# A change to a kernel

A Trainium2 kernel in Tile. Each change is traced through the code before it is run; then its result is given, and at the end why.

## The inputs

From the reference program:

~~~python
kernel_name = 'mk_decoder_preln_d4_seqx_r4_38baa7'
~~~

The reference program's inputs, by name, type and shape:

~~~text
x: float32 [16, 128, 256]
ctx_768: float32 [16, 128, 192]
L0_attn_Wq: float32 [256, 256]
L0_attn_bq: float32 [256]
L0_attn_Wk: float32 [256, 256]
L0_attn_bk: float32 [256]
L0_attn_Wv: float32 [256, 256]
L0_attn_bv: float32 [256]
L0_attn_Wo: float32 [256, 256]
L0_attn_bo: float32 [256]
L0_xattn_Wq: float32 [256, 256]
L0_xattn_bq: float32 [256]
L0_xattn_Wk: float32 [192, 256]
L0_xattn_bk: float32 [256]
L0_xattn_Wv: float32 [192, 256]
L0_xattn_bv: float32 [256]
L0_xattn_Wo: float32 [256, 256]
L0_xattn_bo: float32 [256]
L0_xattn_ln_gamma: float32 [256]
L0_xattn_ln_beta: float32 [256]
L0_ffn_Wr: float32 [256, 32]
L0_ffn_br: float32 [32]
L0_ffn_Wg_s: float32 [256, 128]
L0_ffn_bg_s: float32 [128]
L0_ffn_Wu_s: float32 [256, 128]
L0_ffn_bu_s: float32 [128]
L0_ffn_Wd_s: float32 [128, 256]
L0_ffn_bd_s: float32 [256]
L0_ffn_Wg: float32 [32, 256, 128]
L0_ffn_bg: float32 [32, 128]
L0_ffn_Wu: float32 [32, 256, 128]
L0_ffn_bu: float32 [32, 128]
L0_ffn_Wd: float32 [32, 128, 256]
L0_ffn_bd: float32 [32, 256]
L1_attn_W_q: float32 [256, 256]
L1_attn_W_k: float32 [256, 256]
L1_attn_W_v: float32 [256, 256]
L1_attn_W_o: float32 [256, 256]
L1_attn_centers: float32 [16, 64, 16]
L1_attn_log_scales: float32 [16, 64]
L1_attn_amplitudes: float32 [16, 64]
L1_xattn_Wq: float32 [256, 1024]
L1_xattn_Wk: float32 [192, 1024]
L1_xattn_Wv: float32 [192, 1024]
L1_xattn_Wo: float32 [1024, 256]
L1_xattn_bo: float32 [256]
L1_ffn_w_gate: float32 [1024, 256]
L1_ffn_w_up: float32 [1024, 256]
L1_ffn_w_down: float32 [256, 1024]
L2_attn_norm_w: float32 [256]
L2_attn_out_w_blk: float32 [256, 512]
L2_attn_out_b_blk: float32 [256]
L2_attn_f_in_w: float32 [1288, 256]
L2_attn_f_conv_w: float32 [768, 4]
L2_attn_f_conv_b: float32 [768]
L2_attn_f_dt_bias: float32 [8]
L2_attn_f_A_log: float32 [8]
L2_attn_f_D: float32 [8]
L2_attn_f_gnorm_w: float32 [512]
L2_attn_f_out_w: float32 [256, 512]
L2_attn_b_in_w: float32 [1288, 256]
L2_attn_b_conv_w: float32 [768, 4]
L2_attn_b_conv_b: float32 [768]
L2_attn_b_dt_bias: float32 [8]
L2_attn_b_A_log: float32 [8]
L2_attn_b_D: float32 [8]
L2_attn_b_gnorm_w: float32 [512]
L2_attn_b_out_w: float32 [256, 512]
L2_xattn_Wq: float32 [256, 512]
L2_xattn_Wk: float32 [192, 512]
L2_xattn_Wv: float32 [192, 512]
L2_xattn_Wout: float32 [512, 256]
L2_xattn_bout: float32 [256]
L2_ffn_Wg: float32 [256, 8]
L2_ffn_W1: float32 [8, 256, 512]
L2_ffn_W2: float32 [8, 512, 256]
L3_attn_proj_w: float32 [256, 256]
L3_attn_proj_b: float32 [256]
L3_attn_wq: float32 [16, 16, 16]
L3_attn_wk: float32 [16, 16, 16]
L3_xattn_Wq: float32 [256, 512]
L3_xattn_Wk: float32 [192, 512]
L3_xattn_Wv: float32 [192, 512]
L3_xattn_Wo: float32 [512, 256]
L3_xattn_bo: float32 [256]
L3_ffn_W_fc: float32 [1024, 256]
L3_ffn_b_fc: float32 [1024]
L3_ffn_A_fc: float32 [16, 256]
L3_ffn_B_fc: float32 [1024, 16]
L3_ffn_W_proj: float32 [256, 1024]
L3_ffn_b_proj: float32 [256]
L3_ffn_A_proj: float32 [16, 1024]
L3_ffn_B_proj: float32 [256, 16]
~~~

## The kernel

This version passes the check below. Parts that the changes do not touch are left out, as marked.

~~~python
import inspect
from contextlib import ExitStack
import concourse.bass as bass
import concourse.tile as tile
from concourse import bass_isa, mybir
from concourse.masks import make_identity
from concourse._compat import with_exitstack
F = mybir.dt.float32
BF = mybir.dt.bfloat16
U32 = mybir.dt.uint32
AF = mybir.ActivationFunctionType
ALU = mybir.AluOpType
AX = mybir.AxisListType
PSUM = bass.MemoryType.PSUM
P = 128
B = 16
T = B * P
DM = 256
DC = 192
NG = 4
GB = B // NG
GT = GB * P
# ... lines 23 to 25 left out
class Decoder:
# ... lines 27 to 31 left out
        self.wp = pool("weights", 1)
        self.hp = pool("hidden", 1)
# ... lines 34 to 46 left out
        self.ident = const.tile([P, P], F, tag="ident", name="ident")
# ... lines 48 to 52 left out
        self.eps = const.tile([P, 1], F, tag="eps", name="eps")
        nc.gpsimd.memset(self.eps, EPS)
        self.tri = {}
        for name, step, mult in (("up", 1, -1), ("low", -1, 1)):
# ... lines 57 to 70 left out
        self.bc = const.tile([P, a["bcast"].shape[1]], F, tag="bcast", name="bcast")
# ... lines 72 to 76 left out
        self.ps = self.psum.enter_context(self.tc.tile_pool(name="psum", bufs=1, space=PSUM))
    def close_psum(self):
        self.psum.close()
    def b1(self, name="b1"):
        return self.ps.tile([P, 512], F, tag="b1", name=name, bufs=4)
    def b2(self, name="b2"):
        return self.ps.tile([P, 1024], F, tag="b2", name=name, bufs=2)
    def small(self, shape, name, dt=F, bufs=None):
        return self.sm.tile(shape, dt, tag=f"{name}_{'x'.join(map(str, shape))}", name=name, bufs=bufs)
    def evac(self, out, in_):
        self.flip ^= 1
        if self.flip:
            self.nc.vector.tensor_copy(out, in_)
        else:
            self.nc.scalar.copy(out, in_)
    def slot(self, shape, name):
        return self.wp.tile(shape, F, tag="w8", name=name, bufs=7)
    def load_into(self, dst, key):
        src = self.a[key]
        rows = src.shape[0]
# ... lines 97 to 101 left out
        rows, n = self.a[key].shape
# ... lines 103 to 110 left out
    def row(self, key):
        r = self.wp.tile([1, DM], F, tag="row", name=key, bufs=6)
        self.nc.sync.dma_start(out=r, in_=self.a[key])
        return r
# ... lines 115 to 124 left out
    def mm(self, out, pairs, bias=None):
        n = len(pairs)
        for i, (lhsT, rhs) in enumerate(pairs):
            self.nc.tensor.matmul(out, lhsT, rhs, start=i == 0, stop=i == n - 1 and bias is None)
        if bias is not None:
            self.nc.tensor.matmul(out, self.ones[0:1, 0 : out.shape[0]], bias, start=False, stop=True)
# ... lines 131 to 134 left out
    def transpose_group(self, src, dst, width=DM, shift=None):
# ... lines 136 to 143 left out
    def rsqrt(self, out, in_, scale=1.0):
        self.nc.scalar.activation(out, in_, AF.Sqrt, bias=self.eps[:, 0:1], scale=scale)
        self.nc.vector.reciprocal(out, out)
    def norm_tokens(self, src, dst, engine=None):
        nc = self.nc
        st = self.small([P, GB, 6], "bnst")
        mv = self.small([P, GB, 2], "bnmv")
        rs = self.small([P, GB], "rstd")
# ... lines 152 to 159 left out
    def layernorm(self, g, engine=None):
# ... lines 161 to 164 left out
        hT = self.hp.tile([P, 2, GT], F, tag="hT", name="hT", bufs=5)
        self.transpose_group(h, hT, shift=shift)
# ... lines 167 to 178 left out
        po = self.b1("proj")[:, 0:DM]
# ... lines 180 to 190 left out
    def pinned(self, *a, **k):
        self.tc.keep_in_program_order(self.nc.tensor.matmul(*a, **k))
    def pinned_transpose(self, out, in_):
        self.tc.keep_in_program_order(self.nc.tensor.transpose(out, in_, self.ident))
    def values32(self, wk, pairs, bias, products=None):
# ... lines 196 to 199 left out
        ps = self.b1("v")[:, 0:DM]
# ... lines 201 to 209 left out
        for ps in tiles:
# ... lines 211 to 253 left out
        for i, st in enumerate(tiles):
# ... lines 255 to 267 left out
        ps = self.b1("o16")
# ... lines 269 to 281 left out
        ps = self.b1("o16t")
        for n in range(4):
            self.pinned_transpose(ps[:, n * P : (n + 1) * P], o[:, n * P : (n + 1) * P])
        po = ps.rearrange("p (h d) -> p h d", h=16)
# ... lines 286 to 292 left out
        ps = self.b1("ctr")[:, 0:DM]
# ... lines 294 to 298 left out
        ps = self.b1("proj")[:, 0:DM]
# ... lines 300 to 310 left out
        whole = not inspect.isgeneratorfunction(prologue)
# ... lines 312 to 350 left out
    def normalize(self, c, po, heads, d, eps=None):
# ... lines 352 to 421 left out
        rows, qps, norms = {}, [], {}
        def stats(gs):
            n = len(gs)
            bs = self.small([P, GB, 6], "bnst")
            mv = self.small([P, n, GB, 2], "l1mv")
            rs = self.small([P, n, GB], "l1rs")
            for i, g in enumerate(gs):
                for t in range(GB):
                    nc.vector.bn_stats(bs[:, t, :], self.x[g][:, t, :])
                    nc.vector.bn_aggr(mv[:, i, t, :], bs[:, t, :])
            self.rsqrt(rs, mv[:, :, :, 1])
            for i, g in enumerate(gs):
                rows[g] = mv[:, i], rs[:, i]
        def products(out, pairs):
            for i, (l, r) in enumerate(pairs):
                self.pinned(out, l, r, start=i == 0, stop=i == len(pairs) - 1)
# ... lines 438 to 449 left out
                sq = self.hp.tile([P, 2, GT], F, tag="hT", name="ksq", bufs=5)
                hT = self.hp.tile([P, 2, GT], F, tag="hT", name="hT", bufs=5)
# ... lines 452 to 462 left out
                def turned():
                    for k in range(2):
                        ps = self.b1("tr")
                        for t in range(GB):
                            self.pinned_transpose(ps[:, T4(t)], h[:, t, k * P : (k + 1) * P])
                        self.evac(hT[:, k, :], ps)
# ... lines 469 to 570 left out
        st = self.small([P, GB, 6], "bnst")
        mv = self.small([P, GB, 2], "bnmv")
        rs = self.small([P, GB], "rstd")
# ... lines 574 to 587 left out
        hT = self.hp.tile([P, 2, GT], F, tag="hT", name="hT", bufs=5)
# ... lines 589 to 596 left out
        E, K = 32, 8
# ... lines 598 to 670 left out
                gs = wk.tile([P, GT], F, tag="gs", name="gs", bufs=3)
# ... lines 672 to 674 left out
            def second(e, g, gs):
                pd = self.b2("down").rearrange("p (t d) -> p t d", t=GB)
                for t in range(GB):
                    self.pinned(pd[:, t, :], gs[:, t * P : (t + 1) * P], ws[e][:, 2, :], start=True, stop=True)
                if e < 0:
                    nc.vector.tensor_tensor(self.x[g], self.x[g], pd, ALU.add)
                    return
                for t in range(GB):
                    o = (g * GB + t) * E + e
                    xt = self.x[g][:, t, :]
                    nc.vector.scalar_tensor_tensor(xt, pd[:, t, :], w_all[:, o : o + 1], xt, ALU.mult, ALU.add)
# ... lines 686 to 712 left out
        S = lambda t: slice(t * P, (t + 1) * P)
        R = lambda j: slice(32 * j, 32 * j + 32)
# ... lines 715 to 734 left out
            def products(out, pairs):
                for i, (l, r) in enumerate(pairs):
                    self.pinned(out, l, r, start=i == 0, stop=i == len(pairs) - 1)
# ... lines 738 to 750 left out
                hT = self.hp.tile([P, 2, GT], F, tag="hT", name="hT", bufs=5)
# ... lines 752 to 914 left out
    def xattn64(self, H, names, bias, tag, begin=None):
# ... lines 916 to 920 left out
        R = lambda j: slice(64 * j, 64 * j + 64)
        S = lambda t: slice(t * P, (t + 1) * P)
        units = [(g, n, t) for g in range(NG) for n in range(H // 8) for t in range(GB)]
        with self.tc.tile_pool(name=tag, bufs=1) as wk:
# ... lines 925 to 930 left out
                kb = self.hp.tile([P, 4, GT], BF, tag="hT", name="kb", bufs=5)
# ... lines 932 to 977 left out
            def scores(s, t):
                st = self.b2("st64").rearrange("p (j i q) -> p j i q", j=2, i=4)
# ... lines 980 to 992 left out
            pick = wk.tile([P, 2, 32], F, tag="pick", name="pick")
# ... lines 994 to 998 left out
            nc.gpsimd.affine_select(
                out=spread.rearrange("p i j d -> p (i j) d"),
                in_=self.ones[:, 0:64].unsqueeze(1).to_broadcast([P, 8, 64]),
                pattern=[[-32, 4], [-1, 2], [0, 64]],
                compare_op=ALU.is_equal,
                fill=0.0,
                base=0,
                channel_multiplier=1,
            )
            def sums(e):
                ps = self.b1("d64")[:, 0:P]
                for j in range(2):
                    for i in range(4):
                        self.pinned(ps[32 * i : 32 * i + 32, :], pick[:, j, :], e[:, j, i, :], start=j == 0, stop=j == 1)
                r = wk.tile([P, P], F, tag="r64", name="r64", bufs=2)
                nc.vector.reciprocal(r, ps)
                return r
            def values(v, e, r):
                po, ps = self.b1("o64"), self.b1("rb64")
                for i in range(4):
                    for j in range(2):
                        self.pinned(po[R(j), S(i)], v[:, 2 * i + j, :], e[:, j, i, :], start=i == 0, stop=i == 3)
                for i in range(4):
                    self.pinned(
                        ps[:, S(i)], spread[:, i].rearrange("p j d -> p (j d)"), r, start=i == 0, stop=i == 3
                    )
                rb = wk.tile([P, 512], F, tag="rb64", name="rb64", bufs=2)
                nc.scalar.copy(rb, ps)
                cT = wk.tile([P, 512], F, tag="cT", name="cT", bufs=2)
                nc.vector.tensor_tensor(cT, po, rb, ALU.mult)
                return cT
            def project(g, n, t, cT):
                ps = self.b1("proj")[:, 0:DM]
                for i in range(4):
                    self.pinned(ps, cT[:, S(i)], wo[:, 4 * n + i, :], start=i == 0, stop=i == 3)
                self.add_x(g, t, ps)
            state = {0: prologue(0, 0)}
            nm = maxima(state[0], 0)
# ... lines 1037 to 1042 stand in the diff
                    t = units[m][2]
                    st = scores(state[m // GB], t)
                if 0 < m <= N:
                    k = m - 1
                    cTs[k] = values(state[k // GB][4][units[k][2]], es.pop(k), r)
                if m < N:
# ... lines 1049 to 1055 stand in the diff
                for work in beside.get(m, ()):
                    work()
    def l1_xattn(self):
        self.xattn64(16, [f"L1_xattn_{n}" for n in ("Wq", "Wk", "Wv", "Wo")], "L1_xattn_bo", "l1x", self.l1_ffn_begin)
    def scale8(self, src, unit, name):
        nc = self.nc
        nc.vector.tensor_reduce(unit, src, AX.X, ALU.max, apply_absolute_value=True)
        nc.vector.tensor_scalar(unit, unit, 1e-5, 1.0 / 127.0, ALU.max, ALU.mult)
        q = self.small([P, src.shape[1]], name)
        nc.vector.reciprocal(q, unit)
        return q
    def l1_ffn_begin(self):
        nc = self.nc
        ws = [self.load(f"L1_ffn_{n}") for n in ("w_gate", "w_up", "w_down")]
        flats = [w.rearrange("p c n -> p (c n)") for w in ws]
        vals = self.wp.tile([P, 12], F, tag="l1f", name="l1f")
        mean, part, wsc = vals[:, 0:3], vals[:, 3:6], vals[:, 6:9]
        both = [vals[:, 9:10], vals[:, 10:11]]
        for t, v in zip(both, (MAGIC, -MAGIC)):
            nc.gpsimd.memset(t, v)
        st = {"mean": mean, "up": both[0], "down": both[1], "sg": {}, "hT": []}
        self.l1f = st
# ... lines 1078 to 1100 left out
        hs = {}
        def stats(gs):
            n = len(gs)
            bs = self.small([P, GB, 6], "bnst")
            mv = self.small([P, n, GB, 2], "l1mv")
            rs = self.small([P, n, GB], "l1rs")
            for i, g in enumerate(gs):
                for t in range(GB):
                    nc.vector.bn_stats(bs[:, t, :], self.x[g][:, t, :])
                    nc.vector.bn_aggr(mv[:, i, t, :], bs[:, t, :])
            self.rsqrt(rs, mv[:, :, :, 1])
            for i, g in enumerate(gs):
                hs[g] = mv[:, i], rs[:, i]
        def rows(g):
            mv, rs = hs[g]
            h = self.hp.tile([P, GB, DM], F, tag="h", name="h", bufs=2)
            for t in range(GB):
                nc.vector.tensor_scalar(
                    h[:, t, :], self.x[g][:, t, :], mv[:, t, 0:1], rs[:, t : t + 1], ALU.subtract, ALU.mult
                )
            ds = self.small([P, GB], "l1ds")
            q = self.scale8(h, ds, "l1q")
            for t in range(GB):
                nc.vector.tensor_scalar(h[:, t, :], h[:, t, :], q[:, t : t + 1], MAGIC, ALU.mult, ALU.add)
            sg = self.small([P, 2, GB], "l1sg")
            for i in range(2):
                nc.vector.tensor_scalar(sg[:, i, :], ds, mean[:, i : i + 1], None, ALU.mult)
            st["sg"][g] = sg
            hs[g] = h
        def turn(g):
            if g % 2 == 0:
                st["hT"].append(self.hp.tile([P, 2, 2, GT], BF, tag="hT", name="hTb", bufs=5))
# ... lines 1133 to 1136 left out
                nc.vector.tensor_scalar(st["hT"][g // 2][:, g % 2, k, :], ps, -MAGIC, None, ALU.add)
        st["last"] = [lambda: stats([3]), lambda: rows(3), lambda: turn(3)]
        at = lambda f, *a: lambda: f(*a)
# ... lines 1140 to 1157 left out
        wg, wu, wd = f["w"]
# ... lines 1159 to 1177 left out
                nc.gpsimd.tensor_scalar(dy, dy, f["mean"][:, 2:3], None, ALU.mult)
                return dy, q
            def turned(y):
                yT = wk.tile([P, 8, P], BF, tag="yT", name="yT", bufs=3)
                for n in range(2):
                    ps = self.b1("ytr")
                    for k in range(4):
                        o = (4 * n + k) * P
                        self.pinned_transpose(ps[:, k * P : (k + 1) * P], y[:, 0, o : o + P])
                    nc.scalar.activation(
                        yT[:, 4 * n : 4 * n + 4, :].rearrange("p c n -> p (c n)"), ps, AF.Identity, bias=f["down"]
                    )
                return yT
# ... lines 1191 to 1212 left out
    def l2_attn(self):
        nc = self.nc
        CH, NH = 768, 8
# ... lines 1216 to 1224 left out
        S = lambda t: slice(t * P, (t + 1) * P)
        R = lambda j: slice(32 * j, 32 * j + 32)
        with self.tc.tile_pool(name="l2a", bufs=1) as wk:
# ... lines 1228 to 1239 left out
            each = wk.tile([P, NH], F, tag="each", name="each")
# ... lines 1241 to 1245 left out
            da = self.hp.tile([P, 2, B, 32], F, tag="hT", name="da", bufs=5)
# ... lines 1247 to 1277 left out
                hT = self.hp.tile([P, 2, GT], F, tag="hT", name="hT", bufs=5)
# ... lines 1279 to 1357 left out
            def products(u):
                ps = self.b1("cb")
                for t in range(GB):
                    self.pinned(ps[:, S(t)], u.xs[:, 4, S(t)], u.xs[:, 5, S(t)], start=True, stop=True)
                u.cb = wk.tile([P, GB, P], F, tag="cbm", name="cbm", bufs=2)
                copy(u.cb.rearrange("p t n -> p (t n)"), ps)
# ... lines 1364 to 1434 left out
            def project(u, t):
                ps = self.b1("proj")[:, 0:DM]
                for c in range(4):
                    self.pinned(ps, u.z[:, c, S(t)], pw[:, u.i, c, :], start=c == 0, stop=c == 3)
                return ps
# ... lines 1440 to 1507 left out
            last, ys = None, None
            for m in range(M):
                after = Unit(m + 1) if m + 1 < M else None
                ws = decays(u, 0)
# ... lines 1512 to 1514 left out
                xt = by_token(u, 0)
# ... lines 1516 to 1521 left out
                po = []
                if last:
                    mean = length(last)
# ... lines 1525 to 1527 left out
                    po = [project(last, t) for t in range(2)]
# ... lines 1529 to 1533 left out
                ys = outputs(u, 0, ws, xd)
# ... lines 1535 to 1542 left out
                ws = decays(u, 1)
                xt = by_token(u, 1)
# ... lines 1545 to 1548 left out
                if after:
                    next(cs)
                    channel(after, 1)
                    gate(after, 0)
                    silu(after, 4)
                    channel(after, 2)
                    gate(after, 1)
# ... lines 1556 to 1558 left out
                    gate(after, 2)
                    silu(after, 1)
                    silu(after, 2)
                    gate(after, 3)
                    silu(after, 3)
                ys = outputs(u, 1, ws, xd)
                last, u = u, after
            gated(last, 1, ys)
            squares(last, 1)
            po = [project(last, t) for t in range(2)]
            mean = length(last)
            next(mean)
            next(mean)
            for t in range(GB):
                add(last, t, po[t] if t < 2 else project(last, t))
    def l2_xattn(self):
        self.xattn64(8, [f"L2_xattn_{n}" for n in ("Wq", "Wk", "Wv", "Wout")], "L2_xattn_bout", "l2x", self.l2_ffn_begin)
# ... lines 1576 to 1656 stand in the diff
            number = tile_([1, NB], "number", I32)
            nc.gpsimd.iota(number, pattern=[[1, NB]], base=0, channel_multiplier=0)
            numberf = tile_([1, NB], "numberf")
            nc.gpsimd.tensor_copy(numberf, number)
            run = [tile_([P, 8 + B, E], f"run{i}", BF) for i in range(2)]
            for r in run:
                nc.gpsimd.memset(r[:, 0:8, :], 0.0)
# ... lines 1664 to 1739 stand in the diff
            nc.vector.scalar_tensor_tensor(flat(score), flat(sel), -1.0, flat(score), ALU.add, ALU.add)
            nc.vector.tensor_reduce(m, score, AX.X, ALU.max)
            nc.vector.tensor_scalar(m, m, 0.0, 2.0, ALU.is_ge, ALU.mult)
            nc.vector.tensor_tensor(other, p3, bcast(m), ALU.subtract)
            nc.vector.tensor_tensor(score, score, other, ALU.max)
            gate = tile_([P, B], "gate")
            nc.vector.tensor_reduce(gate, score, AX.X, ALU.max)
            nc.vector.tensor_tensor(score, score, bcast(gate), ALU.is_equal)
            nc.vector.tensor_tensor(score, score, over_t(eight), ALU.mult)
# ... lines 1749 to 1755 stand in the diff
            nc.vector.tensor_scalar(nb, nb, -MAGIC, None, ALU.add)
            own = self.small([P, E], "own8")
            nc.vector.tensor_copy(own, nb)
            for i, k in enumerate((1, 2, 4)):
                src, dst = ends[i % 2], ends[1 - i % 2]
                nc.vector.tensor_tensor(dst[:, 4:], src[:, 4:], src[:, 4 - k : 4 + E - k], ALU.add)
            end = ends[1][:, 4:]
# ... lines 1763 to 1773 stand in the diff
                end[0:1, :].unsqueeze(1).to_broadcast([1, NB, E]),
                numberf.unsqueeze(2).to_broadcast([1, NB, E]),
                ALU.is_le,
            )
            eb = tile_([1, NB], "eb")
            nc.vector.tensor_reduce(eb, done, AX.X, ALU.add)
# ... lines 1780 to 1812 stand in the diff
                    self.pinned_transpose(ps[:, k * P : (k + 1) * P], hbs[-(-b // 4)][:, (b - 1) % 4 if b else 0, k * P : (k + 1) * P])
                hTs[b] = wk.tile([P, 2, P], F, tag="hTs", name="hTs", bufs=3)
                nc.vector.tensor_copy(hTs[b].rearrange("p c n -> p (c n)"), ps)
            def first_product(b):
                ps = self.b1("h1")
                hT = hTs.pop(b)
                for k in range(2):
                    self.pinned(ps, hT[:, k, :], ws[b][0][:, k, :], start=k == 0, stop=k == 1)
                y = wk.tile([P, 512], F, tag="y", name="y", bufs=2)
                nc.scalar.activation(y, ps, AF.Gelu)
                return y
            def turn(b, y):
                ps = self.b1("ytr")
                for c in range(4):
                    self.pinned_transpose(ps[:, c * P : (c + 1) * P], y[:, c * P : (c + 1) * P])
                yTs[b] = wk.tile([P, 4, P], F, tag="yT", name="yT", bufs=2)
                nc.vector.tensor_copy(yTs[b].rearrange("p c n -> p (c n)"), ps)
            def second_product(b):
                po = self.b1("h2")[:, 0:DM]
                yT = yTs.pop(b)
                for c in range(4):
# ... lines 1834 to 1840 stand in the diff
                if b + 1 < NB:
                    fetch(b + 1)
                y = first_product(b)
                if b + 1 < NB:
                    tokens(b + 1)
                if b:
# ... lines 1847 to 1859 stand in the diff
        G = lambda g: slice(g * GT, (g + 1) * GT)
        orders = []
        for j in range(4):
            q, k = [0, 0, 0, 1, 1, 1, 2], [0, 1, 2, 0, 1, 2, 0]
# ... lines 1864 to 1868 left out
        wqk = self.slot([P, 2, 2, P], "wqk")
        for i, n in enumerate(("L3_wq_heads", "L3_wk_heads")):
            self.load_into(wqk[:, i], n)
        pT = [self.slot([P, T], "pT") for _ in range(2)]
        es = [self.slot([P, 4, GT], "e") for _ in range(3)]
        parts = self.tc.dram_tile([3, 2, 2 * P, T], BF, name="parts")
        row1 = self.tc.dram_tile([64, P], BF, name="row1")
        shifts = [self.tc.dram_tile([8, P], BF, name=f"shifts{i}") for i in range(4)]
        def pinned(*a, **k):
            self.tc.keep_in_program_order(nc.tensor.matmul(*a, **k))
        def turned(*a):
            self.tc.keep_in_program_order(nc.tensor.transpose(*a))
        def moved(queue, **k):
            self.tc.keep_in_program_order(queue.dma_start(**k))
        with self.tc.tile_pool(name="l3a", bufs=1) as wk:
# ... lines 1884 to 1889 left out
            onesb = wk.tile([64, P], BF, tag="onesb", name="onesb")
# ... lines 1891 to 1911 left out
                ss = [self.hp.tile([P, 2, 2, GT], BF, tag="hT", name="parts", bufs=5) for _ in range(2)]
# ... lines 1913 to 1928 left out
            hTs = {}
            def transposed(g):
                h = self.layernorm(g)
                hT = self.hp.tile([P, 2, GT], F, tag="hT", name="hT", bufs=5)
# ... lines 1933 to 1939 left out
            def project(g):
                ps = two("pT")
                hT = hTs.pop(g)
                for half in range(2):
                    for k in range(2):
                        pinned(ps[:, half, :], pw[:, k, half * P : (half + 1) * P], hT[:, k, :], start=k == 0, stop=k == 1)
                    nc.scalar.activation(
                        pT[half][:, G(g)], ps[:, half, :], AF.Identity, bias=self.c("L3_proj_b")[:, half : half + 1]
                    )
                    yield
# ... lines 1950 to 2141 left out
        ws = [self.load("L3_W_fcT"), self.load("L3_W_projT")]
# ... lines 2143 to 2219 left out
    bcast = {
        "ln_gamma": i["L0_xattn_ln_gamma"],
        "ln_beta": i["L0_xattn_ln_beta"],
        "L0_br": i["L0_ffn_br"],
        "L2_dt_bias": both("dt_bias"),
        "L2_A_log": both("A_log"),
    }
    for table, parts, axis in ((COLS, cols, 1), (BCAST, bcast, 0)):
# ... lines 2228 to 2245 left out
    turned = lambda v: np.swapaxes(v.reshape(2, 4, 2, -1), 1, 2)
# ... lines 2247 to 2290 left out
~~~

## The check

Each version is built for the chip and then run in the instruction-level simulator with its race detector on. The run must end, and the outputs must be finite and agree with the reference within bounds. A version can fail by a data race, a semaphore race, a deadlock, NaN or inf, wrong values, a read of memory that it has not written, or a refusal by the build. The simulator fills memory that was never written with NaN and refuses most reads of bytes that still belong to an earlier tile. Tile gives a tile its slot at its first write; tiles of one tag take their slots in the order in which the code first writes them, while other ready work may be reordered; a deadlock over slots is found when the kernel is built.

## Change 1, to the kernel above

~~~diff
--- before.py
+++ after.py
@@ -1037,6 +1037,8 @@
             N = len(units)
             es, cTs = {}, {}
             for m in range(N + 2):
+                if m == N:
+                    project(*units[m - 2], cTs.pop(m - 2))
                 if 0 < m <= N:
                     r = sums(es[m - 1])
                 if m < N:
@@ -1049,7 +1051,7 @@
                     es[m] = exponentials(st, nm)
                     if m + 1 < N:
                         nm = maxima(state[(m + 1) // GB], units[m + 1][2])
-                if m > 1:
+                if m > 1 and m != N:
                     project(*units[m - 2], cTs.pop(m - 2))
                 if m < N and t == GB - 2 and m + 2 < N:
                     state[(m + 2) // GB] = prologue(*units[m + 2][:2])
@@ -1576,81 +1578,125 @@
     def l2_ffn_begin(self):
         nc = self.nc
         E = 8
-        wg = self.wp.tile([P, 2, 32], F, tag="wg2", name="wg2")
-        nc.gpsimd.memset(wg, 0.0)
-        nc.sync.dma_start(out=wg[:, :, 0:E], in_=self.a["L2_ffn_Wg"].rearrange("(c p) n -> p c n", p=P))
-        zero = self.hp.tile([P, DM], F, tag="hT", name="zero", bufs=5)
+        I32 = mybir.dt.int32
+        wg = self.wp.tile([P, 2, E], F, tag="wg2", name="wg2")
+        nc.sync.dma_start(out=wg, in_=self.a["L2_ffn_Wg"].rearrange("(c p) n -> p c n", p=P))
+        W = DM + 1
+        zero = self.hp.tile([P, W], F, tag="hT", name="zero", bufs=5)
         nc.gpsimd.memset(zero, 0.0)
-        NB = B + E - 1
-        hs = self.tc.dram_tile([NB * P, DM], F, name="hs")
+        nc.gpsimd.iota(zero[:, DM:W].bitcast(I32), pattern=[[1, 1]], base=T, channel_multiplier=1)
+        NB = B - 2 + E - 1
+        hs = self.tc.dram_tile([NB * P, W], F, name="hs")
         for b in range(NB):
             nc.sync.dma_start(out=hs[b * P : (b + 1) * P, :], in_=zero)
-        h = [self.slot([P, 8, DM], "hall") for _ in range(2)]
-        st = {"hs": hs, "h": h}
+        h = [self.slot([P, 7, W], "hall") for _ in range(2)]
+        for i in range(2):
+            nc.gpsimd.iota(h[i][:, :, DM:W].bitcast(I32), pattern=[[P, 7], [0, 1]], base=(2 + 7 * i) * P, channel_multiplier=1)
+        st = {"hs": hs, "h": h, "NB": NB}
         self.l2f = st
-        vals = {}
-        def stats(gs):
-            n = len(gs)
+        vals, logit = {}, {}
+        def tables():
+            pr = self.hp.tile([P, 1024], F, tag="h", name="pr", bufs=2)
+            p3, same = pr[:, 0:128], pr[:, 128:256]
+            bits, own = pr[:, 256:336].bitcast(I32), pr[:, 336:346].bitcast(I32)
+            pick, j8, mine, e8 = pr[:, 352:360], pr[:, 360:368], pr[:, 368:376], pr[:, 376:384]
+            j8i = pr[:, 384:392].bitcast(I32)
+            nc.gpsimd.iota(j8i, pattern=[[1, 8]], base=0, channel_multiplier=0)
+            nc.gpsimd.tensor_copy(j8, j8i)
+            nc.vector.tensor_reduce(pick, self.ident.rearrange("p (q j) -> p j q", j=8), AX.X, ALU.add)
+            nc.vector.tensor_reduce(e8, self.ident.rearrange("p (e q) -> p e q", e=E), AX.X, ALU.add)
+            nc.gpsimd.tensor_copy(same.rearrange("p (e q) -> p e q", e=E), e8.unsqueeze(2).to_broadcast([P, E, 16]))
+            nc.vector.tensor_tensor(mine, pick, j8, ALU.mult)
+            nc.vector.tensor_reduce(mine[:, 0:1], mine, AX.X, ALU.add)
+            for i in range(10):
+                nc.vector.tensor_scalar(bits[:, 8 * i : 8 * i + 8], j8, float(1 << (3 * i)), None, ALU.mult)
+                nc.vector.tensor_scalar(own[:, i : i + 1], mine[:, 0:1], float(1 << (3 * i)), None, ALU.mult)
+            st.update(p3=p3.rearrange("p (t e) -> p t e", e=E), same=same, bits=bits, own=own, pick=pick)
+        def stats(ts):
+            n = len(ts)
             bs = self.small([P, GB, 6], "bnst")
-            mv = self.small([P, n, GB, 2], "l1mv")
-            rs = self.small([P, n, GB], "l1rs")
-            for i, g in enumerate(gs):
-                for t in range(GB):
-                    nc.vector.bn_stats(bs[:, t, :], self.x[g][:, t, :])
-                    nc.vector.bn_aggr(mv[:, i, t, :], bs[:, t, :])
-            self.rsqrt(rs, mv[:, :, :, 1])
-            for i, g in enumerate(gs):
-                vals[g] = mv[:, i], rs[:, i]
-        def rows(g):
-            mv, rs = vals[g]
-            for t in range(GB):
-                nc.vector.tensor_scalar(
-                    h[g // 2][:, g % 2 * GB + t, :], self.x[g][:, t, :], mv[:, t, 0:1], rs[:, t : t + 1], ALU.subtract, ALU.mult
-                )
-        def logits(g):
-            hT = self.hp.tile([P, 2, GT], F, tag="hT", name="hT", bufs=5)
-            for k in range(2):
-                ps = self.b1("tr")
-                for t in range(GB):
-                    self.pinned_transpose(ps[:, t * P : (t + 1) * P], h[g // 2][:, g % 2 * GB + t, k * P : (k + 1) * P])
-                self.evac(hT[:, k, :], ps)
-            r = slice(32 * g, 32 * g + 32)
-            ps = self.b1("lT")
-            for k in range(2):
-                self.pinned(ps[r, :], wg[:, k, :], hT[:, k, :], start=k == 0, stop=k == 1)
-            if g == 0:
-                st["lT"] = self.hp.tile([P, GT], F, tag="h", name="lT", bufs=2)
-            nc.scalar.copy(st["lT"][r, :], ps[r, :])
-        st["last"] = [lambda: stats([3]), lambda: rows(3), lambda: logits(3)]
+            mv = self.small([P, 8, 2], "l1mv")[:, 0:n]
+            rs = self.small([P, 8], "l1rs")[:, 0:n]
+            for i, t in enumerate(ts):
+                nc.vector.bn_stats(bs[:, i % GB, :], self.x[t // GB][:, t % GB, :])
+                nc.vector.bn_aggr(mv[:, i, :], bs[:, i % GB, :])
+            self.rsqrt(rs, mv[:, :, 1])
+            for i, t in enumerate(ts):
+                vals[t] = mv[:, i, 0:1], rs[:, i : i + 1]
+        def row(t):
+            return h[(t - 2) // 7][:, (t - 2) % 7, 0:DM] if t > 1 else st["first"][:, t, :]
+        def rows(ts):
+            if ts[0] == 0:
+                st["first"] = self.hp.tile([P, 2, DM], F, tag="hT", name="hfirst", bufs=5)
+            for t in ts:
+                mean, root = vals[t]
+                nc.vector.tensor_scalar(row(t), self.x[t // GB][:, t % GB, :], mean, root, ALU.subtract, ALU.mult)
+        def logits(ts):
+            n = len(ts)
+            S = lambda i: slice(i * P, (i + 1) * P)
+            if ts[0] == 0:
+                hT = self.hp.tile([P, 2, GT], F, tag="h", name="hTd", bufs=2)
+                st["hT"] = hT
+            else:
+                hT = self.hp.tile([P, 2, n * P], F, tag="hT", name="hT", bufs=5)
+            if n > 2:
+                for k in range(2):
+                    ps = self.b1("tr")[:, 0 : n * P]
+                    for i, t in enumerate(ts):
+                        self.pinned_transpose(ps[:, S(i)], row(t)[:, S(k)])
+                    self.evac(hT[:, k, :], ps)
+            else:
+                ps = self.b1("tr")[:, 0 : 2 * n * P]
+                for k in range(2):
+                    for i, t in enumerate(ts):
+                        self.pinned_transpose(ps[:, S(k * n + i)], row(t)[:, S(k)])
+                nc.vector.tensor_copy(hT.rearrange("p k n -> p (k n)"), ps)
+            ps = self.b1("logits")[:, 0 : n * E]
+            for i in range(n):
+                for k in range(2):
+                    self.pinned(ps[:, i * E : (i + 1) * E], hT[:, k, S(i)], wg[:, k, :], start=k == 0, stop=k == 1)
+            p = st["p3"][:, ts[0] : ts[-1] + 1, :]
+            l3 = ps.rearrange("p (t e) -> p t e", e=E)
+            m = self.small([P, B], "m16")[:, 0:n]
+            nc.vector.tensor_reduce(m, l3, AX.X, ALU.max)
+            nc.vector.tensor_tensor(p, l3, m.unsqueeze(2).to_broadcast([P, n, E]), ALU.subtract)
+        def softmax(g):
+            p = st["p3"][:, g * GB : (g + 1) * GB, :]
+            pf = p.rearrange("p t e -> p (t e)")
+            nc.scalar.activation(pf, pf, AF.Exp)
+            m = self.small([P, B], "m16")[:, 0:GB]
+            nc.vector.tensor_reduce(m, p, AX.X, ALU.add)
+            nc.vector.reciprocal(m, m)
+            nc.vector.tensor_tensor(p, p, m.unsqueeze(2).to_broadcast([P, GB, E]), ALU.mult)
+        def table():
+            self.tc.keep_in_program_order(nc.scalar.activation(self.small([P, 1], "dy"), self.eps, AF.Exp))
+        G = lambda *gs: [t for g in gs for t in range(g * GB, (g + 1) * GB)]
+        st["last"] = [lambda: stats([15]), table, lambda: rows([15]), lambda: logits([15]), lambda: softmax(3)]
         at = lambda f, *a: lambda: f(*a)
         return {
-            10: [at(stats, [0, 1]), at(rows, 0)],
-            11: [at(rows, 1), at(logits, 0)],
-            12: [at(logits, 1)],
-            14: [at(stats, [2]), at(rows, 2)],
-            15: [at(logits, 2)],
+            10: [tables, at(stats, G(0, 1)), at(rows, G(0))],
+            11: [at(rows, G(1)), at(logits, G(0))],
+            12: [at(logits, G(1)), at(softmax, 0)],
+            13: [at(stats, G(2)), at(softmax, 1), at(rows, G(2))],
+            14: [at(logits, G(2))],
+            15: [at(softmax, 2)],
+            16: [at(stats, [12, 13, 14]), at(rows, [12, 13, 14]), at(logits, [12, 13, 14])],
         }
     def l2_ffn(self):
         nc = self.nc
         E, CAP = 8, T // 8
-        NB = B + E - 1
+        f = self.l2f
+        NB, W = f["NB"], DM + 1
         I32 = mybir.dt.int32
-        hs = self.l2f["hs"]
-        ys = self.tc.dram_tile([NB * P, DM], F, name="ys")
+        hs = f["hs"]
+        ys = self.tc.dram_tile([T + P, DM], F, name="ys")
+        S = lambda t: slice(t * P, (t + 1) * P)
         with self.tc.tile_pool(name="l2f", bufs=1) as wk:
             tile_ = lambda shape, name, dt=F, bufs=1: wk.tile(shape, dt, tag=name, name=name, bufs=bufs)
             onesb = tile_([P, P], "onesb", BF)
             nc.gpsimd.memset(onesb, 1.0)
             upb = tile_([P, P], "upb", BF)
             nc.gpsimd.tensor_copy(upb, self.tri["up"])
-            bits = tile_([P, 15, 3], "bits", I32)
-            for i in range(15):
-                for j in range(3):
-                    nc.gpsimd.memset(bits[:, i, j : j + 1], (j + 1) << (2 * i))
-            m8 = tile_([P, E], "m8")
-            nc.vector.tensor_reduce(m8, self.ident.rearrange("p (t e) -> p e t", e=E), AX.X, ALU.add)
-            same = tile_([P, B, E], "same")
-            nc.gpsimd.tensor_copy(same, m8.unsqueeze(1).to_broadcast([P, B, E]))
             eight = tile_([P, E], "eight")
             for n in range(E):
                 nc.gpsimd.memset(eight[:, n : n + 1], float(E - n))
@@ -1664,76 +1710,131 @@
             ends = [tile_([P, 4 + E], f"ends{i}") for i in range(2)]
             for r in ends:
                 nc.gpsimd.memset(r[:, 0:4], 0.0)
-            for work in self.l2f["last"]:
+            def weights(e):
+                w = self.slot([P, 2, 1024], "W12")
+                w1 = w[:, 0, :].rearrange("p (c f) -> p c f", c=2)
+                w2 = w[:, 1, :].rearrange("p (c d) -> p c d", c=4)
+                for dst, name in ((w1, "W1"), (w2, "W2")):
+                    a = self.a[f"L2_ffn_{name}"]
+                    src = a[e : e + 1] if isinstance(e, int) else a[bass.ds(e, 1)]
+                    nc.sync.dma_start(out=dst, in_=src.rearrange("o (c p) f -> p (o c) f", p=P))
+                return w1, w2
+            yd = tile_([P, E, 2 * DM], "yd")
+            def dense():
+                hT = f["hT"]
+                def second(e, w2, yT):
+                    po = self.b1("yd")
+                    for t in range(2):
+                        for c in range(4):
+                            self.pinned(
+                                po[:, t * DM : (t + 1) * DM], yT[:, c, S(t)], w2[:, c, :], start=c == 0, stop=c == 3
+                            )
+                            if c % 2:
+                                if t and c == 3:
+                                    nc.scalar.copy(yd[:, e, :], po)
+                                yield
+                last = None
+                for e in range(E):
+                    w1, w2 = weights(e)
+                    ps = self.b2("h1d").rearrange("p (c n) -> p c n", c=4)
+                    for c in range(4):
+                        for k in range(2):
+                            self.pinned(ps[:, c, :], w1[:, k, S(c)], hT[:, k, 0 : 2 * P], start=k == 0, stop=k == 1)
+                        if c < 3:
+                            yield
+                    yT = tile_([P, 4, 2 * P], "yTd", bufs=2)
+                    nc.scalar.activation(yT, ps, AF.Gelu)
+                    yield
+                    if last:
+                        yield from second(*last)
+                    last = e, w2, yT
+                yield from second(*last)
+            pieces = dense()
+            def fill(n):
+                for _ in range(n):
+                    next(pieces, None)
+            def products(out, pairs):
+                for i, (l, r) in enumerate(pairs):
+                    self.pinned(out, l, r, start=i == 0, stop=i == len(pairs) - 1)
+            p3 = f["p3"]
+            flat = lambda a: a.rearrange("p t e -> p (t e)")
+            bcast = lambda a: a.unsqueeze(2).to_broadcast([P, B, E])
+            over_t = lambda a, n=B: a.unsqueeze(1).to_broadcast([P, n, E])
+            pT = tile_([P, 8 * P], "pT")
+            copies = tile_([P, 8, E, 2, 8], "copies")
+            def copied(g):
+                i = g % 2 * GB
+                nc.vector.tensor_copy(
+                    copies[:, i : i + GB, :, g // 2, :],
+                    p3[:, g * GB : (g + 1) * GB, :].unsqueeze(3).to_broadcast([P, GB, E, 8]),
+                )
+            def turned(k):
+                ps = self.b1("pT")
+                for i in range(4):
+                    self.pinned_transpose(ps[:, S(i)], copies[:, 4 * k + i].rearrange("p e c j -> p (e c j)"))
+                nc.vector.tensor_copy(pT[:, k * 512 : (k + 1) * 512], ps)
+            for work in f["last"]:
                 work()
-            h = self.l2f["h"]
-            early = self.small([P, 1], "dy")
-            nc.scalar.activation(early, self.eps, AF.Exp)
-            lT = self.l2f["lT"]
-            ps = self.b1("logits")
-            for t in range(GB):
-                self.pinned_transpose(ps[:, t * P : (t + 1) * P], lT[:, t * P : (t + 1) * P])
-            p3 = tile_([P, B, E], "p3")
-            flat = lambda a: a.rearrange("p t e -> p (t e)")
-            by_group = lambda a: a.rearrange("p (g t) e -> p g t e", g=NG)
-            m = self.small([P, B], "m16")
-            l3 = ps.rearrange("p (t g n) -> p g t n", t=GB, g=NG)[:, :, :, 0:E]
-            m4 = m.rearrange("p (g t) -> p g t", g=NG)
-            nc.vector.tensor_reduce(m4, l3, AX.X, ALU.max)
-            bcast = lambda a: a.unsqueeze(2).to_broadcast([P, B, E])
-            over_t = lambda a: a.unsqueeze(1).to_broadcast([P, B, E])
-            nc.vector.tensor_tensor(by_group(p3), l3, m4.unsqueeze(3).to_broadcast([P, NG, GB, E]), ALU.subtract)
-            nc.scalar.activation(flat(p3), flat(p3), AF.Exp)
-            nc.vector.tensor_reduce(m, p3, AX.X, ALU.add)
-            nc.vector.reciprocal(m, m)
-            nc.vector.tensor_tensor(p3, p3, bcast(m), ALU.mult)
-            ps = self.b1("pT")[:, 0:P]
-            self.pinned_transpose(ps, flat(p3))
-            pT = tile_([P, P], "pT")
-            nc.vector.tensor_copy(pT, ps)
-            best = tile_([P, 4], "best")
-            nc.vector.memset(best, 0.0)
-            thr = best[:, 3:4]
-            cand = tile_([P, 3], "cand", I32)
-            mask = tile_([P, P], "mask", BF)
-            count = tile_([P, 3], "count")
-            for i in range(14, -1, -1):
-                nc.vector.tensor_tensor(cand, bits[:, i], thr.bitcast(I32).to_broadcast([P, 3]), ALU.bitwise_or)
-                for j in range(3):
-                    nc.vector.tensor_scalar(
-                        mask, pT, cand.bitcast(F)[:, j : j + 1], 0.0, ALU.is_ge, ALU.add, accum_out=count[:, j : j + 1]
-                    )
-                ps = self.b1("count")[:, 0:3]
-                self.pinned(ps, flat(same), count, start=True, stop=True)
-                nc.vector.scalar_tensor_tensor(best[:, 0:3], ps, CAP - 0.5, cand.bitcast(F), ALU.is_ge, ALU.mult)
+            for g in (0, 2, 1):
+                copied(g)
+            turned(0)
+            copied(3)
+            fill(3)
+            turned(1)
+            thr = tile_([P, 1], "thr")
+            best = tile_([P, 8], "best")
+            cand = tile_([P, 9], "cand", I32)
+            mask = tile_([P, 8 * P], "mask", BF)
+            count = tile_([P, 1], "count")
+            counts = tile_([P, 8], "counts")
+            for i in range(9, -1, -1):
+                b8 = slice(8 * i, 8 * i + 8)
+                if i == 9:
+                    own, all8 = f["own"][:, i : i + 1], f["bits"][:, b8]
+                else:
+                    own, all8 = cand[:, 8:9], cand[:, 0:8]
+                    nc.vector.tensor_tensor(own, f["own"][:, i : i + 1], thr.bitcast(I32), ALU.bitwise_or)
+                nc.vector.tensor_scalar(mask, pT, own.bitcast(F), 0.0, ALU.is_ge, ALU.add, accum_out=count)
+                nc.vector.tensor_scalar(counts, f["pick"], count, None, ALU.mult)
+                if i < 9:
+                    nc.vector.tensor_tensor(all8, f["bits"][:, b8], thr.bitcast(I32).to_broadcast([P, 8]), ALU.bitwise_or)
+                ps = self.b1("count")[:, 0:8]
+                products(ps, [(f["same"], counts)])
+                fill(2)
+                nc.vector.scalar_tensor_tensor(best, ps, CAP - 0.5, all8.bitcast(F), ALU.is_ge, ALU.mult)
                 nc.vector.tensor_reduce(thr, best, AX.X, ALU.max)
             ps = self.b1("thr")[:, 0:P]
             self.pinned_transpose(ps, thr.to_broadcast([P, P]))
-            thrf = ps.rearrange("p (t e) -> p t e", e=E)
-            def ranks(mask):
-                nc.vector.tensor_copy(run[0][:, 8:, :], mask)
+            fill(1)
+            thrf = over_t(ps.rearrange("p (e q) -> p e q", e=E)[:, :, 0])
+            def ranks(mask, n):
+                end = 8 + n
+                nc.vector.tensor_copy(run[0][:, 8:end, :], mask)
                 for i, k in enumerate((1, 2, 4, 8)):
                     src, dst = run[i % 2], run[1 - i % 2]
-                    nc.vector.tensor_tensor(dst[:, 8:, :], src[:, 8:, :], src[:, 8 - k : 8 + B - k, :], ALU.add)
+                    nc.vector.tensor_tensor(dst[:, 8:end, :], src[:, 8:end, :], src[:, 8 - k : end - k, :], ALU.add)
                 ps = self.b1("rank")
-                self.mm(ps[:, 0 : B * E], [(upb, flat(mask)), (onesb, flat(run[0][:, 7 : 7 + B, :]))])
-                self.mm(ps[:, B * E : (B + 1) * E], [(onesb, run[0][:, 7 + B, :])])
-                return ps[:, 0 : B * E].rearrange("p (t e) -> p t e", e=E), ps[:, B * E : (B + 1) * E]
+                fill(1)
+                products(ps[:, 0 : n * E], [(upb, flat(mask)), (onesb, flat(run[0][:, 7 : end - 1, :]))])
+                products(ps[:, n * E : (n + 1) * E], [(onesb, run[0][:, end - 1, :])])
+                return ps[:, 0 : n * E].rearrange("p (t e) -> p t e", e=E), ps[:, n * E : (n + 1) * E]
             above = tile_([P, B, E], "above", BF)
             equal = tile_([P, B, E], "equal", BF)
             nc.vector.tensor_tensor(above, p3, thrf, ALU.is_gt)
             nc.vector.tensor_tensor(equal, p3, thrf, ALU.is_equal)
             ps = self.b1("above")[:, 0 : B * E]
-            self.mm(ps, [(onesb, flat(above))])
+            products(ps, [(onesb, flat(above))])
             n = self.small([P, E], "rest8")
             nc.vector.tensor_reduce(n, ps.rearrange("p (t e) -> p e t", e=E), AX.X, ALU.add)
             rest = self.small([P, E], "rest8")
             nc.vector.tensor_scalar(rest, n, -1.0, float(CAP), ALU.mult, ALU.add)
-            rank, _ = ranks(equal)
+            rank, _ = ranks(equal, B)
+            fill(4)
             sel = tile_([P, B, E], "sel")
             nc.vector.tensor_tensor(sel, rank, over_t(rest), ALU.is_le)
             nc.vector.tensor_tensor(sel, sel, equal, ALU.mult)
             nc.vector.tensor_tensor(sel, sel, above, ALU.add)
+            m = self.small([P, B], "m16")
             score = tile_([P, B, E], "score")
             other = tile_([P, B, E], "other")
             nc.vector.tensor_tensor(score, p3, sel, ALU.mult)
@@ -1749,7 +1850,8 @@
             nc.vector.tensor_reduce(m, score, AX.X, ALU.max)
             oh = tile_([P, B, E], "oh", BF)
             nc.vector.tensor_tensor(oh, score, bcast(m), ALU.is_equal)
-            rank, n = ranks(oh)
+            D = B - 2
+            rank, n = ranks(oh[:, 2:, :], D)
             nb = ends[0][:, 4:]
             nc.vector.tensor_scalar(nb, n, 1.0 / P, 0.5 - 1.0 / 256, ALU.mult, ALU.add)
             nc.vector.tensor_scalar(nb, nb, MAGIC, None, ALU.add)
@@ -1763,11 +1865,12 @@
             first = self.small([P, E], "first8")
             nc.vector.tensor_tensor(first, end, own, ALU.subtract)
             nc.vector.tensor_scalar(first, first, float(P), -1.0, ALU.mult, ALU.add)
-            nc.vector.tensor_tensor(other, rank, over_t(first), ALU.add)
-            nc.vector.tensor_tensor(other, other, oh, ALU.mult)
-            nc.vector.tensor_reduce(m, other, AX.X, ALU.add)
+            o14 = other[:, 2:, :]
+            nc.vector.tensor_tensor(o14, rank, over_t(first, D), ALU.add)
+            nc.vector.tensor_tensor(o14, o14, oh[:, 2:, :], ALU.mult)
+            nc.vector.tensor_reduce(m[:, 2:], o14, AX.X, ALU.add)
             at = tile_([P, B], "at", U32)
-            nc.vector.tensor_copy(at, m)
+            nc.vector.tensor_copy(at[:, 2:], m[:, 2:])
             done = tile_([1, NB, E], "done")
             nc.vector.tensor_tensor(
                 done,
@@ -1780,33 +1883,38 @@
             nc.vector.tensor_scalar(eb, eb, float(E - 1), None, ALU.min)
             ebi = tile_([1, NB], "ebi", I32)
             nc.vector.tensor_copy(ebi, eb)
-            moves = []
-            for t in range(B):
-                i = nc.gpsimd.indirect_dma_start(
-                    hs[:, :], bass.IndirectOffsetOnAxis(ap=at[:, t : t + 1], axis=0), h[t // 8][:, t % 8, :], None
-                )
+            def each(moves, i):
                 for j in moves:
                     self.tc.declare_no_dep(i.ins, j.ins, reason="the rows of different tokens are different")
                 moves.append(i)
-            hbs, hTs, ws, yTs = {}, {}, {}, {}
+            moves = []
+            for t in range(2, B):
+                i = nc.gpsimd.indirect_dma_start(
+                    hs[:, :],
+                    bass.IndirectOffsetOnAxis(ap=at[:, t : t + 1], axis=0),
+                    f["h"][(t - 2) // 7][:, (t - 2) % 7, :],
+                    None,
+                )
+                each(moves, i)
+            fill(64)
+            w2 = tile_([P, 2, E], "w2")
+            nc.vector.tensor_tensor(w2, oh[:, 0:2, :], gate[:, 0:2].unsqueeze(2).to_broadcast([P, 2, E]), ALU.mult)
+            for e in range(E):
+                for t in range(2):
+                    xt = self.x[0][:, t, :]
+                    nc.vector.scalar_tensor_tensor(
+                        xt, yd[:, e, t * DM : (t + 1) * DM], w2[:, t, e : e + 1], xt, ALU.mult, ALU.add
+                    )
+            hbs, hTs, ws, yTs, backs = {}, {}, {}, {}, []
             def fetch(b):
                 if b == 0 or b % 4 == 1:
                     k = min(4, NB - b) if b else 1
-                    hbs[-(-b // 4)] = wk.tile([P, 4, DM], F, tag="hb", name="hb", bufs=3)
+                    hbs[-(-b // 4)] = wk.tile([P, 4, W], F, tag="hb", name="hb", bufs=3)
                     nc.scalar.dma_start(
                         out=hbs[-(-b // 4)][:, 0:k, :], in_=hs[b * P : (b + k) * P, :].rearrange("(b p) d -> p b d", p=P)
                     )
                 e = nc.sync.value_load(ebi[0:1, b : b + 1], min_val=0, max_val=E - 1)
-                w = self.slot([P, 2, 1024], "W12")
-                w1 = w[:, 0, :].rearrange("p (c f) -> p c f", c=2)
-                w2 = w[:, 1, :].rearrange("p (c d) -> p c d", c=4)
-                nc.sync.dma_start(
-                    out=w1, in_=self.a["L2_ffn_W1"][bass.ds(e, 1)].rearrange("o (c p) f -> p (o c) f", p=P)
-                )
-                nc.sync.dma_start(
-                    out=w2, in_=self.a["L2_ffn_W2"][bass.ds(e, 1)].rearrange("o (c p) d -> p (o c) d", p=P)
-                )
-                ws[b] = w1, w2
+                ws[b] = weights(e)
             def tokens(b):
                 ps = self.b1("htr")[:, 0:DM]
                 for k in range(2):
@@ -1834,7 +1942,9 @@
                     self.pinned(po, yT[:, c, :], ws[b][1][:, c, :], start=c == 0, stop=c == 3)
                 yo = wk.tile([P, DM], F, tag="yo", name="yo", bufs=2)
                 nc.scalar.copy(yo, po)
-                nc.scalar.dma_start(out=ys[b * P : (b + 1) * P, :], in_=yo)
+                ids = hbs[-(-b // 4)][:, (b - 1) % 4 if b else 0, DM:W].bitcast(U32)
+                i = nc.gpsimd.indirect_dma_start(ys[:, :], bass.IndirectOffsetOnAxis(ap=ids, axis=0), yo, None)
+                each(backs, i)
             fetch(0)
             tokens(0)
             for b in range(NB):
@@ -1847,13 +1957,17 @@
                     second_product(b - 1)
                 turn(b, y)
             second_product(NB - 1)
-            for t in range(B):
-                back = wk.tile([P, DM], F, tag="back", name="back", bufs=4)
-                nc.gpsimd.indirect_dma_start(
-                    back, None, ys[:, :], bass.IndirectOffsetOnAxis(ap=at[:, t : t + 1], axis=0)
+            for g in range(NG):
+                t0 = 0 if g else 2
+                back = wk.tile([P, GB, W], F, tag="hb", name="back", bufs=3)[:, :, 0:DM]
+                nc.sync.dma_start(
+                    out=back[:, t0:, :],
+                    in_=ys[(g * GB + t0) * P : (g + 1) * GT, :].rearrange("(t p) d -> p t d", p=P),
                 )
-                xt = self.x[t // GB][:, t % GB, :]
-                nc.vector.scalar_tensor_tensor(xt, back, gate[:, t : t + 1], xt, ALU.mult, ALU.add)
+                for t in range(t0, GB):
+                    xt = self.x[g][:, t, :]
+                    n = g * GB + t
+                    nc.vector.scalar_tensor_tensor(xt, back[:, t, :], gate[:, n : n + 1], xt, ALU.mult, ALU.add)
     def l3_attn(self):
         nc = self.nc
         r = lambda j: slice(32 * j, 32 * j + 32)
~~~

### Trace

1. Hunks in order.
- a, b: `project` of unit N-2 moves to the top of trip `m == N`; tag `b1`, `cT` (bufs=2).
- c: `l2_ffn_begin`: `wg` shrinks to [P,2,8]; `zero`, `hs`, `h` gain an id column (W=257); NB goes 23 to 21; `tables()` writes `pr` (tag `h`); `stats`, `rows`, `logits` work per token tile; new `softmax`, `table`, `first` (tag `hT`), `hTd` (tag `h`); schedule keys 10 to 16. `ys` becomes T+P rows; `bits`, `m8`, `same` leave `l2f`.
- d: `weights`, generator `dense` (tags `w8`, `b1`, `b2`, `yd`, `yTd`), `copies`, `pT`, base-8 search, `ranks(mask, n)`.
- e, f: ranks and `at` over tiles 2 to 15.
- g: scatter of 14 tiles, `fill(64)`, dense add, `hb` width W.
- h: `yo` scattered by id. i: read-back through tag `hb`.

2. Hunks a, b. For l2x, H=8, so N=16 and unit = tile. At m=16 `project` pops `cTs[14]`, written at m=15. At m=17 it pops `cTs[15]`. Each unit is projected once. For l1x, N=32 behaves alike.

3. Does `stats` read `x` before its projection? Tile u is added in trip u+2, before `beside`. Key 10 needs tiles 0 to 7 (done by m=9). Key 13 needs 8 to 11 (tile 11 at m=13). Key 16 needs 12 to 14 (m=16). Tile 15 is in `last`. All are in time. `softmax(3)` follows `logits([12,13,14])` and `logits([15])`, so `p3` is complete.

4. Slots of tag `h` (bufs=2). `pr` is written at m=10, `hTd` at m=11, and both live into `l2_ffn`. The passing code held one slot (`lT`) from m=11. Does a prologue want an `h` slot later? The condition `t == GB - 2 and m + 2 < N` fires at m=2, 6, 10; at m=14, 16<16 is false. The m=10 call precedes `tables`. Its body is left out; if it used `h` lazily it would still take the free slot before `hTd` at m=11 at the latest boundary shown. No cycle appears in the printed lines.

5. Tag `hT` (bufs=5). `first` is written at m=10 and last read by `logits(G(0))` at m=11: one short-lived extra. `zero` is released after 21 DMAs. `logits(G(0))` no longer takes an `hT` slot. The prologue is left out but for the line of `kb`, which takes this tag.

6. Tag `w8` (bufs=7). [P,7,257] fp32 is 7196 bytes, under 8192. The two `h` tiles are now first written by `iota` at the start of `xattn64` rather than at m=10. With Wq, Wk, Wv, Wout at most four slots if one each, that gives six. In `dense`, two `h` plus experts e and e-1 give four.

7. Tables. `pick[p,j]` = 1 where p%8==j; `e8[p,e]` = 1 where p//16==e; `same[p,e*16+q]` = `e8[p,e]`. `mine[:,0]` = p%8; in-place reduce writes one column. Largest `bits` value is 7·2^27, exact in fp32, converted to int32, below 2^30; 1.0 is 0x3F800000 < 2^30. Offsets 256:336, 336:346, 352:392 are disjoint, and only written ranges are read.

8. Search. `copies[:, i, e, c, j]` = p of tile c·8+i: g=0 gives i 0..3, c 0; g=2 i 0..3, c 1; g=1 and g=3 give i 4..7. `turned(0)` follows g=0 and g=2; `turned(1)` follows `copied(3)`. Partition e·16+c·8+j of `pT` holds 1024 tokens of half c. `counts` = `pick`·`count`; the matmul with `same` sums both halves for candidate j. Digit j=0 repeats `thr`, which already has count ≥256, so `thr` never falls; at i=9 it is 0 with count 2048. At i=9 the table is used directly, so `thr` is written before its first read. `thrf` takes q=0 columns, one PSUM input per instruction.

9. PSUM rotation with `fill`. `dense` yields 4 times for e=0, 8 times for e=1..7, 4 in the tail: 64, and `fill(64)` drains it. A `po` tile of `yd` spans four yields and is copied before the fourth. Yields consumed: 3, then 2 per trip (5, 7, ..., 23), 24, 25, 29, 30. `po` of expert 0 is written in yields 9 to 12, beside at most three `count` tiles, each released by its `scalar_tensor_tensor`, which does not wait on `yd`. `po` of expert 2 covers 25 to 28: live are `thr` and `above` (already read) and `rank`. `rank` is named before `fill(1)` but written after `yd`; different names, same tag `b1`, written in code order. `rank` is read after `fill(4)`, which adds only a `b2` write. Four slots suffice.

10. Groups in one bank. `yd` t=1 starts after t=0 stopped; `h1d` c=1 starts after c=0 in bank 0. The Trainium skill, "PSUM — Partial Sum Buffer", states that a first matmul clears bits, not data, so closed groups survive; `pinned` keeps the order. `logits` and `ranks` run their groups one after another too. With n=1 the `tr` view is 256 wide, matching `hT` [P,2,128]. `dense` reads `hTd[:, k, 0:256]`, tiles 0 and 1.

11. Count of blocks. 14·128=1792 tokens over 8 experts need at most 14+7=21 blocks: NB=21. `ranks(…,14)` reads `run[:, 8-k:22-k]`; rows 0:8 are zero and rows up to 21 are written in this call. Only `at[:, 2:]` is written and read.

12. Ids. `h[i][p,s,256]` = (2+7i+s)·128+p, the token index. Pad rows carry 2048+p, inside `ys` (2176 rows). Pads from different partitions of one block have distinct ids? A pad row of block b at partition p keeps id T+p, and real ids are unique, so indices are unique within one DMA, as the Trainium skill, "DMA: Bandwidth & Descriptors", requires. The ids travel as raw bits by DMA; transposes read columns 0:256 only.

13. Across blocks. `each(backs, i)` declares no dependency between any two scatters into `ys`. Real rows differ. Pad rows do not: 21·128−1792 = 896 pad rows fall on 128 dump rows, so several scatters write row T+p. Are they ordered otherwise? `yo` has bufs=2: the copy of block b+2 waits for scatter b to finish, so b and b+2 are ordered through the slot. Blocks b and b+1 use different slots; nothing printed orders them, and the same DMA page states that one queue does not order two DMAs' writes.

14. Do neighbours share a pad? An expert's pads sit at the top partitions of its last block. Unused blocks past `end` are all pads. Any unused block neighbours either another unused one or the last used block, whose partition 127 is a pad unless the count is a multiple of 128. With all 21 used, pads total 896 over 8 last blocks of at most 127 each (1016), which needs nearly every count just above a multiple of 128: unlikely. So blocks 19 and 20, typically, both write row 2175 with no order. The declared reason is false for those rows. In the passing `hs` scatter every written row was distinct.

15. Remaining. Read-back covers `ys` rows 256 to 2047, each written once; `back` [P,4,257] matches tag `hb`. Space grows by about `yd` 16 KiB, `yTd` 8, `pT` 3.5, `copies` 4, `mask` 2, less `back` 4; the total cannot be formed. Whether the detector treats a declared pair as exempt, the Trainium skill does not say.

16. Weighing. Values, slots and first writes close. Dump rows are never read, so outputs stay right. The one fault in the printed lines is the unordered write pair on rows T+p of `ys` between adjacent blocks. A refusal for space, or an exemption of declared pairs giving a pass, remains possible. The forecast is a data race on DRAM.

Verdict before the run: it fails with a data race (chance of passing: 45 in 100).

### Result

The version failed with a data race.

~~~text
RaceCondition: Single-core race (core 0)
WRITE(ys_15723) without proper synchronization with prior op WRITE(ys_15723) that updates DMASW6_49 to 64, but this WRITE only waited on DMASW6_49 >= 48. Both are SDMA packets (numbered per (queue, engine) ring, over the whole run, in the order their producers registered them): prior is packet #30 on SWDGE queue 0 (qPoolDynamic) engine 8; current is packet #31 on SWDGE queue 0 (qPoolDynamic) engine 8: same ring (engine 8), but no packet from #30 up to (not including) #31 carries DMB or WB, and a bit on the later packet itself orders nothing before it. Remedy: DMB or WB on the earlier packet (o [cut]
Prior Instruction I-16919 :  PL DMACopy wait:S[Activation_49]>=1044 out=[dt.float32@ys_15723_set:[[256, 2176], [1, 256]]] in=[dt.float32@yo_16915_set:[[256, 128], [1, 256]], dt.uint32@hb_16689_set+1027:[[1028, 128], [1, 1]], R[Pool_last_index_16917]] queue=qPoolDynamic mode=Copy oob_is_err=True cce_op=AluOpType.bypass single_packet=False ant_dge_precooked=False  update:S[DMASW6_49]+=16
Current Instruction I-16958 :  PL DMACopy wait:S[Activation_49]>=1046 out=[dt.float32@ys_15723_set:[[256, 2176], [1, 256]]] in=[dt.float32@yo_16954_set:[[256, 128], [1, 256]], dt.uint32@hb_16847_set+256:[[1028, 128], [1, 1]], R[Pool_last_index_16956]] queue=qPoolDynamic mode=Copy oob_is_err=True cce_op=AluOpType.bypass single_packet=False ant_dge_precooked=False  update:S[DMASW7_49]+=16
~~~

## Trying a fix

Steps 13 and 14 found it: I-16919 (`hb` offset 1027, slot 3) and I-16958 (slot 0) are neighbouring scatters into `ys`; the current one waited only for DMASW6_49 >= 48, not 64. Dropping the false `each(backs, i)` restores the missing wait; the reason holds for `hs`, whose rows differ.

~~~diff
--- before.py
+++ after.py
@@ -1906,5 +1906,5 @@
                         xt, yd[:, e, t * DM : (t + 1) * DM], w2[:, t, e : e + 1], xt, ALU.mult, ALU.add
                     )
-            hbs, hTs, ws, yTs, backs = {}, {}, {}, {}, []
+            hbs, hTs, ws, yTs = {}, {}, {}, {}
             def fetch(b):
                 if b == 0 or b % 4 == 1:
@@ -1944,6 +1944,5 @@
                 nc.scalar.copy(yo, po)
                 ids = hbs[-(-b // 4)][:, (b - 1) % 4 if b else 0, DM:W].bitcast(U32)
-                i = nc.gpsimd.indirect_dma_start(ys[:, :], bass.IndirectOffsetOnAxis(ap=ids, axis=0), yo, None)
-                each(backs, i)
+                nc.gpsimd.indirect_dma_start(ys[:, :], bass.IndirectOffsetOnAxis(ap=ids, axis=0), yo, None)
             fetch(0)
             tokens(0)
~~~

Every scatter into `ys` now depends on the one before through the tensor itself, so it waits for the full 16 increments before writing a shared dump row. No tile, slot or space is added, and the edges run forward in block order, so no cycle arises. The build and the run up to block 16 have already gone through; what could still fail is a later fault, in the last blocks, the read-back through tag `hb`, or the values. Chance of passing: 86 in 100.

The patched version passed the check.

The pass confirms that ordering the scatters into `ys` removes the reported race and shows no second fault; the patched version was not run on a chip. The patch cures the fault but orders more than it must: blocks that share no dump row now wait too, so the overlap of neighbouring scatters is given up. Pad ids that differ per block, set where `zero` is filled, with a larger `ys`, are another place to mend. The message does not name block 16, but its numbers fit it: if the 14 scatters into `hs` are the only earlier DMAs on the Pool queue and each DMA puts one packet on engine 8, counted from 0, packet #30 belongs to block 16, whose slot in `hb` is 3.

## Why change 1 failed

Declaring two scatters independent is safe only if they never write one row or if something else orders them, as the reuse of a `yo` slot orders blocks b and b+2. Without it, a later scatter waits for the earlier one's completion count. The rule comes from the message and agrees with the page on DMA that step 12 names. Before the change no scatter wrote `ys`: each block went to its own rows by plain DMA.

On a chip the writes would be unordered too, but the read-back takes only rows 256 to 2047, so only the checker objects.

The trace in hindsight. The forecast of a data race was right. Step 13 decided it, with the shared pad ids and the declared independence.

Step 9 is false in "`fill(4)`, which adds only a `b2` write": yields 26 to 28 also write `po` of tag `b1`, and only yield 29 writes `b2`. No slot count changes.

Step 6 is false for the second `h` tile in "rather than at m=10": the passing code first wrote that tile at m=14, in `rows(2)`. The slot count of step 6 does not rest on it.

Step 14 gave blocks 19 and 20 as an example. The message reports another pair, in slots 3 and 0 of `hb`, and does not refute the example, whose slots are 2 and 3.

The result settles the doubts of steps 15 and 16: the build found space, and this declared pair was not exempt. Steps 4, 5 and 6 rested on left-out lines of the prologue and the weight loads; the pass of the patched version shows no fault there.

To carry over. When several indirect scatters into one tensor are declared independent, check that their index sets are disjoint across DMAs, pad and dump rows included, or that something else orders each pair that shares a row. A pad id that depends only on the partition repeats in every block that has a pad at that partition.
